# A change to a kernel

A Trainium2 kernel in Tile. Each change is traced through the code before it is run; then its result is given, and at the end why.

## The inputs

The reference program's inputs, by name, type and shape:

~~~text
x: float32 [32, 64, 128]
ctx_1024: float32 [32, 1601, 128]
mask_BxS2_bk0: bool [32, 1601]
L0_xattn_ln_x_g: float32 [128]
L0_xattn_ln_x_b: float32 [128]
L0_xattn_ln_l_g: float32 [128]
L0_xattn_ln_l_b: float32 [128]
L0_xattn_Wq: float32 [128, 1024]
L0_xattn_Wkv: float32 [128, 2048]
L0_xattn_Wout: float32 [1024, 128]
L0_xattn_ln_o_g: float32 [128]
L0_xattn_ln_o_b: float32 [128]
L0_attn_Wq: float32 [128, 128]
L0_attn_bq: float32 [128]
L0_attn_Wk: float32 [128, 128]
L0_attn_bk: float32 [128]
L0_attn_Wv: float32 [128, 128]
L0_attn_bv: float32 [128]
L0_attn_Wo: float32 [128, 128]
L0_attn_bo: float32 [128]
L0_attn_slopes: float32 [16]
L0_ffn_clip_x: float32 [1]
L0_ffn_clip_down: float32 [1]
L0_ffn_w_gate: float32 [352, 128]
L0_ffn_w_up: float32 [352, 128]
L0_ffn_w_down: float32 [128, 352]
~~~

## The kernel

This version passes the check below.

~~~python
from contextlib import ExitStack
from dataclasses import replace
import concourse.bass as bass
import concourse.tile as tile
from concourse import bass_isa, mybir
from concourse._compat import with_exitstack
FP = mybir.dt.float32
U8 = mybir.dt.uint8
I32 = mybir.dt.int32
AF = mybir.ActivationFunctionType
ALU = mybir.AluOpType
AX = mybir.AxisListType
PSUM = bass.MemoryType.PSUM
P = 128
D = 128
B = 32
SL = 64
NP = B // 2
S2 = 1601
SW = 448
CAPS = [448] * 9 + [320] * 8 + [192] * 7 + [64] * 8
H = 16
E = 64
HD = D // H
FI = 352
EPS = 1e-5
BIG = 1e30
MAGIC = 12582912.0
QMAX = 127.0
@with_exitstack
def perceiver_layer(
    ctx: ExitStack,
    tc: tile.TileContext,
    x, context, mask,
    ln_x_g, ln_x_b, ln_l_g, ln_l_b, wq, wkv, wout, ln_o_g, ln_o_b,
    swq, sbq, swk, sbk, swv, sbv, swo, sbo, slopes,
    clip_x, clip_down, w_gate, w_up, w_down,
    out,
):
    nc = tc.nc
    const = ctx.enter_context(tc.tile_pool(name="const", bufs=1))
    prep = ctx.enter_context(tc.tile_pool(name="prep", bufs=1, side="right"))
    early = ExitStack()
    look = early.enter_context(tc.tile_pool(name="look", bufs=1, side="right"))
    small = ctx.enter_context(tc.tile_pool(name="small", bufs=4))
    ps_s = ctx.enter_context(tc.tile_pool(name="ps_s", bufs=3, space=PSUM))
    ps_t = ctx.enter_context(tc.tile_pool(name="ps_t", bufs=2, space=PSUM))
    ps_m = ctx.enter_context(tc.tile_pool(name="ps_m", bufs=3, space=PSUM))
    def bank_t():
        return ps_t.tile([P, 512], FP, tag="t", name="bank_t")
    def bank_m():
        return ps_m.tile([P, 512], FP, tag="m", name="bank_m")
    def bank_s():
        return ps_s.tile([P, 512], FP, tag="s", name="bank_s")
    def piece(eng, shape, src, name, pool=prep, dtype=FP):
        r = pool.tile(shape, dtype, name=name, tag=name)
        eng.dma_start(out=r, in_=src)
        return r
    heads = wkv.rearrange("d (k c f) -> d k c f", k=2, f=P)
    mk = piece(nc.sync, [B, S2], mask, "mk", look, dtype=U8)
    wq_sb = piece(nc.sync, [P, 8, P], wq.rearrange("d (c f) -> d c f", f=P), "wq_sb", look)
    wk_sb = piece(nc.sync, [P, 8, P], heads[:, 0], "wk_sb", look)
    def row(ap, n=D, name=None):
        return piece(nc.scalar, [P, n], ap.partition_broadcast(P), name, const)
    gl_r, bl_r = row(ln_l_g, name="gl_r"), row(ln_l_b, name="bl_r")
    gx_r, bx_r = row(ln_x_g, name="gx_r"), row(ln_x_b, name="bx_r")
    sw_sb = prep.tile([P, 4, D], FP, name="sw_sb")
    for j, w in enumerate((swq, swk, swv, swo)):
        nc.scalar.dma_start(out=sw_sb[:, j, :], in_=w)
    wv_sb = piece(nc.scalar, [P, 8, P], heads[:, 1], "wv_sb")
    wout_sb = piece(nc.scalar, [P, 8, D], wout.rearrange("(c f) d -> f c d", f=P), "wout_sb")
    sbq_c = piece(nc.scalar, [P, 1], sbq.unsqueeze(1), "sbq_c", const)
    sbk_c = piece(nc.scalar, [P, 1], sbk.unsqueeze(1), "sbk_c", const)
    slo_r = row(slopes, H, name="slo_r")
    sbv_r, sbo_r = row(sbv, name="sbv_r"), row(sbo, name="sbo_r")
    go_r, bo_r = row(ln_o_g, name="go_r"), row(ln_o_b, name="bo_r")
    ones = const.tile([P, P], FP, name="ones")
    nc.vector.memset(ones, 1.0)
    free = const.tile([P, P], FP, name="free")
    nc.vector.tensor_tensor_scan(free, ones, ones, 0.0, ALU.mult, ALU.add)
    square = const.tile([P, 32], FP, name="square")
    nc.vector.transpose(square, free[:, :32])
    own_p = square[:, :1]
    for g in range(1, 4):
        nc.vector.tensor_scalar_add(
            own_p[32 * g : 32 * g + 32], own_p[32 * g : 32 * g + 32], 32.0 * g
        )
    ident = const.tile([P, P], FP, name="ident")
    nc.vector.tensor_scalar(ident, free, own_p, None, ALU.is_equal)
    mhalf = const.tile([P, NP], FP, name="mhalf")
    nc.gpsimd.memset(mhalf, -0.5)
    order = const.tile([1, B], I32, name="order")
    arm = const.tile([1, 1], I32, name="arm")
    most = look.tile([1, B], FP, name="most")
    for cap in sorted(set(CAPS), reverse=True):
        lo = CAPS.index(cap)
        nc.gpsimd.memset(most[:, lo : lo + CAPS.count(cap)], cap * B + B - 0.5)
    back = look.tile([B, S2], FP, name="back")
    units = ones[:B, :1].to_broadcast([B, S2])
    nc.vector.tensor_tensor_scan(back, units, units, float(S2 + 1), ALU.mult, ALU.subtract)
    need = look.tile([B, 1], FP, name="need")
    nc.vector.tensor_tensor_reduce(
        out=back, in0=mk, in1=back, scale=1.0, scalar=0.0,
        op0=ALU.mult, op1=ALU.max, accum_out=need,
    )
    key = look.tile([B, 1], FP, name="key")
    nc.vector.tensor_scalar(key, need, float(B), own_p[:B], ALU.mult, ALU.add)
    bt = bank_t()
    nc.tensor.transpose(bt[:1, :B], key, ident[:B, :B])
    left = look.tile([1, B], FP, name="left")
    nc.vector.tensor_scalar_add(left, bt[:1, :B], -1.0)
    rank = look.tile([1, B], FP, name="rank")
    for r in range(0, B, 8):
        nc.vector.max(out=rank[:, r : r + 8], in_=left)
        if r + 8 < B:
            nc.vector.match_replace(
                out=left, in_to_replace=rank[:, r : r + 8], in_values=left, imm_value=-1.0
            )
    nc.vector.tensor_copy(order, rank)
    nc.vector.tensor_single_scalar(order, order, B - 1, op=ALU.bitwise_and)
    over = look.tile([1, B], FP, name="over")
    nc.vector.tensor_tensor(over, rank, most, ALU.is_gt)
    far = look.tile([1, 1], FP, name="far")
    nc.vector.tensor_reduce(far, over, AX.X, ALU.max)
    nc.vector.tensor_tensor(arm, far, over[:, :1], ALU.add)
    def batch(t, u, engine=mybir.EngineType.SP):
        r = t if u == 0 else B - 1 - t
        return nc.values_load(
            order[:, r : r + 1], engines=[engine], min_val=0, max_val=B - 1,
            skip_runtime_bounds_check_because="five bits of an integer",
        )
    x1 = const.tile([P, NP, D], FP, name="x1")
    def per_tile(st, n):
        return st.unsqueeze(2).to_broadcast([P, n, D])
    def per_col(r, n):
        return r.unsqueeze(1).to_broadcast([P, n, D])
    def normalise(dst, src, n, sq, eng):
        mean = small.tile([P, n], FP, tag=f"mean{n}", name="mean")
        nc.vector.tensor_reduce(mean, src, AX.X, ALU.add)
        nc.vector.tensor_scalar_mul(mean, mean, 1.0 / D)
        eng.tensor_tensor(dst, src, per_tile(mean, n), ALU.subtract)
        nc.scalar.activation(sq, dst, AF.Square)
        rstd = small.tile([P, n], FP, tag=f"rstd{n}", name="rstd")
        nc.vector.tensor_reduce(rstd, sq, AX.X, ALU.add)
        nc.vector.tensor_scalar(rstd, rstd, 1.0 / D, EPS, ALU.mult, ALU.add)
        nc.gpsimd.tensor_tensor(rstd, rstd, mhalf[:, :n], ALU.pow)
        eng.tensor_tensor(dst, dst, per_tile(rstd, n), ALU.mult)
    def affine(dst, n, g, b, eng):
        eng.tensor_tensor(dst, dst, per_col(g, n), ALU.mult)
        eng.tensor_tensor(dst, dst, per_col(b, n), ALU.add)
    turn = [0]
    def evacuate(dst, src):
        turn[0] ^= 1
        if turn[0]:
            nc.scalar.copy(dst, src)
        else:
            nc.vector.tensor_copy(dst, src)
    def transposed(dst, srcs, copy=None):
        n = len(srcs)
        w = srcs[0].shape[0]
        bt = bank_t().rearrange("p (j c) -> p j c", c=P)
        for j, s in enumerate(srcs):
            nc.tensor.transpose(bt[:, j, :w], s, ident[:w, :w])
        (copy or evacuate)(dst, bt[:, :n, :w])
    a_sb = const.tile([P, H, D], FP, name="a_sb")
    b_sb = const.tile([P, H, D], FP, name="b_sb")
    swT = const.tile([P, 4, D], FP, name="swT")
    wqT = look.tile([P, 8, D], FP, name="wqT")
    wkT = look.tile([P, 8, D], FP, name="wkT")
    wvT = prep.tile([P, 8, D], FP, name="wvT")
    def turn_weight(dst, src, c, copy=None):
        transposed(dst[:, c : c + 4, :], [src[:, c + j, :] for j in range(4)], copy)
    def head_products(dst, left, right, scale, g):
        for par in range(2):
            pm = bank_m().rearrange("p (j c) -> p j c", c=D)
            rows = slice(E * par, E * par + E)
            for j in range(4):
                nc.tensor.matmul(
                    pm[:, j, :],
                    lhsT=left[rows, 4 * g + j, :],
                    rhs=right[rows, 4 * g + j, :],
                    start=True,
                    stop=True,
                )
            view = dst.rearrange("p (g j r) c -> p g r j c", g=2, r=2)[:, g, par]
            nc.scalar.mul(view, pm, scale)
    for g in range(2):
        turn_weight(wqT, wq_sb, 4 * g, nc.scalar.copy)
        turn_weight(wkT, wk_sb, 4 * g, nc.vector.tensor_copy)
        head_products(a_sb, wqT, wkT, E ** -0.5, g)
    blk8 = const.tile([P, H // 2], FP, name="blk8")
    sbkx = const.tile([P, H // 2], FP, name="sbkx")
    bias = const.tile([P, H, SL], FP, name="bias")
    def late_constants(k):
        if k == 0:
            for c in (0, 4):
                turn_weight(wvT, wv_sb, c)
        elif k < 3:
            head_products(b_sb, wvT, wout_sb, 1.0, k - 1)
        else:
            turn_weight(swT, sw_sb, 0)
            blk = small.tile([P, H], FP, tag="blk", name="blk")
            nc.vector.tensor_reduce(
                blk, ident.rearrange("p (h d) -> p h d", d=HD), AX.X, ALU.add
            )
            nc.vector.tensor_tensor(blk8, blk[:, : H // 2], blk[:, H // 2 :], ALU.add)
            nc.vector.tensor_scalar(sbkx, blk8, sbk_c, None, ALU.mult)
            dist = small.tile([P, SL], FP, tag="dist", name="dist", bufs=1)
            for r in range(2):
                half = slice(r * SL, (r + 1) * SL)
                nc.vector.tensor_scalar(
                    dist[half], free[half, :SL], own_p[half], float(r * SL),
                    ALU.subtract, ALU.add,
                )
            nc.vector.tensor_tensor(
                bias,
                dist.unsqueeze(1).to_broadcast([P, H, SL]),
                slo_r.unsqueeze(2).to_broadcast([P, H, SL]),
                ALU.mult,
            )
    widths = [min(P, FI - c * P) for c in range((FI + P - 1) // P)]
    NC = len(widths)
    guT = const.tile([P, 2, FI], FP, name="guT")
    dnT = const.tile([P, NC, D], FP, name="dnT")
    x3 = const.tile([P, NP, D], FP, name="x3")
    tops = const.tile([P, NP], FP, name="tops")
    magic = const.tile([P, 1], FP, name="magic")
    nc.gpsimd.memset(magic, -MAGIC)
    clips = []
    for k, clip in enumerate((clip_x, clip_down)):
        c = piece(nc.scalar, [P, 1], clip.partition_broadcast(P), f"clip{k}", const)
        clips.append(c)
    def clip_scales():
        for c in clips:
            nc.scalar.activation(c, c, AF.Exp, scale=-1.0)
            nc.vector.tensor_scalar(c, c, QMAX, QMAX, ALU.mult, ALU.add)
            nc.vector.reciprocal(c, c)
    def ffn_weight(pool, k, c):
        if k < 2:
            w, n = widths[c], D
            src = (w_gate, w_up)[k][c * P : c * P + w, :]
        else:
            w, n = P, FI
            src = w_down
        nat = pool.tile([P, FI], FP, tag="nat", name=f"nat{k}{c}", bufs=1)
        nc.sync.dma_start(out=nat[:w, :n], in_=src)
        nat = nat[:w, :n]
        s = small.tile([P, 1], FP, tag="ws", name="ws")
        nc.vector.tensor_reduce(s[:w], nat, AX.X, ALU.max, apply_absolute_value=True)
        nc.vector.tensor_scalar_mul(s[:w], s[:w], 1.0 / QMAX)
        rs = small.tile([P, 1], FP, tag="wrs", name="wrs")
        nc.vector.reciprocal(rs[:w], s[:w])
        nc.gpsimd.tensor_scalar(nat, nat, rs[:w], QMAX, ALU.mult, ALU.min)
        nc.gpsimd.tensor_scalar(nat, nat, -QMAX - 1.0, MAGIC, ALU.max, ALU.add)
        nc.gpsimd.tensor_scalar(nat, nat, MAGIC, s[:w], ALU.subtract, ALU.mult)
        if k < 2:
            transposed(guT[:, k, c * P : c * P + w].unsqueeze(1), [nat])
        else:
            for j, wj in enumerate(widths):
                bt = bank_t()
                nc.tensor.transpose(bt[:wj, :D], nat[:, j * P : j * P + wj], ident)
                evacuate(dnT[:wj, j, :], bt[:wj, :D])
    def attention(actx, name, caps):
        keep = actx.enter_context(tc.tile_pool(name=f"keep{name}", bufs=1))
        two = actx.enter_context(tc.tile_pool(name=f"two{name}", bufs=2))
        narrow = max(caps) <= SW
        def cap(t, u):
            return caps[t if u == 0 else B - 1 - t]
        def shape(t, u):
            nt, rest = divmod(cap(t, u) - SL, P)
            return nt, rest, [P] * (1 + nt) + [rest] * (rest > 0), SL + cap(t, u)
        n_max = [max(len(shape(t, u)[2]) for t in range(NP)) for u in range(2)]
        k_max = [max(shape(t, u)[3] for t in range(NP)) for u in range(2)]
        NX, NA = (3, 2) if narrow else (1, 1)
        xns = [
            [keep.tile([P, n_max[u], D], FP, name=f"xn{u}_{i}", tag=f"xn{u}_{i}") for i in range(NX)]
            for u in range(2)
        ]
        addends = [
            [keep.tile([P, k_max[u]], FP, name=f"ad{u}_{i}", tag=f"ad{u}_{i}") for i in range(NA)]
            for u in range(2)
        ]
        vxs = [
            keep.tile([P, H // 2, 2, 2, HD + 1], FP, name=f"vx{i}", tag=f"vx{i}") for i in range(2)
        ]
        lat = [slice(u * SL, (u + 1) * SL) for u in range(2)]
        tok = [lat[1], lat[0]]
        for u in range(2):
            for x_ in xns[u]:
                nc.gpsimd.memset(x_[lat[u], 0, :], 0.0)
                if not narrow:
                    nc.gpsimd.memset(x_[:, n_max[u] - 1, :], 0.0)
            for a_ in addends[u]:
                nc.gpsimd.memset(a_[:, lat[u]], 0.0)
        def clear_values():
            for i in range(2):
                nc.gpsimd.memset(vxs[i], 0.0)
                for r in range(2):
                    nc.gpsimd.memset(vxs[i][r * SL : (r + 1) * SL, :, :, r, HD:], 1.0)
        masks, lns, lnTs, xTs, qTs, oTs, probs, pTs = {}, {}, {}, {}, {}, {}, {}, {}
        def load_x(t, u):
            nc.sync.dma_start(
                out=x1[lat[u], t, :],
                in_=x[bass.ds(batch(t, u), 1)].rearrange("b i d -> (b i) d"),
            )
        def load(t, u):
            r = xns[u][t % NX]
            nt, rest, _, _ = shape(t, u)
            first = S2 - cap(t, u)
            b = batch(t, u)
            rows = context[bass.ds(b, 1)].rearrange("b s d -> (b s) d")
            nc.sync.dma_start(out=r[tok[u], 0, :], in_=rows[first : first + SL])
            lo = first + SL
            if nt:
                nc.sync.dma_start(
                    out=r[:, 1 : 1 + nt, :],
                    in_=rows[lo : lo + nt * P].rearrange("(p n) d -> p n d", n=nt),
                )
            if rest:
                nc.sync.dma_start(out=r[:rest, 1 + nt, :], in_=rows[S2 - rest :])
            m = two.tile([P, cap(t, u)], U8, tag=f"mask{u}", name=f"mask{t}_{u}")
            nc.sync.dma_start(
                out=m,
                in_=mask[bass.ds(b, 1)].rearrange("b s -> (b s)")[first:].partition_broadcast(P),
            )
            masks[t, u] = m
        def rstd_of(mv, n, twice=False):
            rstd = small.tile([P, n], FP, tag=f"rstd{n}{name}", name="rstd")
            nc.vector.tensor_scalar(
                rstd, mv[:, :, 1], 1.0 + EPS if twice else 1.0, EPS * EPS if twice else EPS,
                ALU.mult, ALU.add,
            )
            nc.gpsimd.tensor_tensor(rstd, rstd, mhalf[:, :n], ALU.pow)
            return rstd
        def latents(t):
            n = two.tile([P, D], FP, tag="ln", name=f"ln{t}")
            norm1(n, x1[:, t, :], twice=True)
            nc.vector.tensor_tensor(n, n, gl_r, ALU.mult)
            nc.vector.tensor_tensor(n, n, bl_r, ALU.add)
            lns[t] = n
        def latents_T(t):
            lnT = two.tile([P, P], FP, tag="lnT", name=f"lnT{t}")
            transposed(lnT.unsqueeze(1), [lns[t]], nc.scalar.copy)
            lnTs[t] = lnT
        def prepare(t, u):
            nt, rest, tiles, sk = shape(t, u)
            n_all = len(tiles)
            xn = xns[u][t % NX][:, :n_all]
            st = small.tile([P, n_max[u], 6], FP, tag=f"st{name}{u}", name="st")
            mv = small.tile([P, n_max[u], 2], FP, tag=f"mv{name}{u}", name="mv")
            for n in range(n_all):
                nc.vector.bn_stats(out=st[:, n, :], in_=xn[:, n, :])
                nc.vector.bn_aggr(out=mv[:, n, :], in_=st[:, n, :])
            rstd = rstd_of(mv[:, :n_all], n_all)
            shift = small.tile([P, n_max[u]], FP, tag=f"shift{name}{u}", name="shift")
            nc.vector.scalar_tensor_tensor(
                shift[:, :n_all], mv[:, :n_all, 0], -1.0, rstd, ALU.mult, ALU.mult
            )
            for n in range(n_all):
                nc.scalar.activation(
                    xn[:, n, :], xn[:, n, :], AF.Identity,
                    bias=shift[:, n : n + 1], scale=rstd[:, n : n + 1],
                )
            affine(xn, n_all, gx_r, bx_r, nc.vector)
            nc.gpsimd.tensor_copy(xn[lat[u], 0, :], lns[t][lat[u]])
            m, ad = masks.pop((t, u)), addends[u][t % NA]
            lo, hi = SL, SL + nt * P
            nc.gpsimd.tensor_scalar(
                ad[:, tok[u]], m[:, :SL], BIG, -BIG, ALU.mult, ALU.add
            )
            if nt:
                nc.gpsimd.tensor_scalar(
                    ad[:, P : P + nt * P].rearrange("q (n p) -> q n p", p=P),
                    m[:, lo:hi].rearrange("q (p n) -> q n p", n=nt),
                    BIG, -BIG, ALU.mult, ALU.add,
                )
            if rest:
                nc.gpsimd.tensor_scalar(
                    ad[:, P + nt * P : sk], m[:, hi:], BIG, -BIG, ALU.mult, ALU.add
                )
        def keys_T(t, u):
            nt, rest, _, sk = shape(t, u)
            xn = xns[u][t % NX]
            xT = two.tile(
                [P, k_max[u]], FP, tag=f"xT{u}", name=f"xT{t}_{u}", bufs=2 if narrow else 1
            )
            view = xT[:, : (1 + nt) * P].rearrange("p (n c) -> p n c", c=P)
            for n in range(0, 1 + nt, 4):
                e = min(n + 4, 1 + nt)
                transposed(view[:, n:e, :], [xn[:, j, :] for j in range(n, e)], nc.scalar.copy)
            if rest:
                transposed(xT[:, (1 + nt) * P :].unsqueeze(1), [xn[:rest, 1 + nt, :]])
            xTs[t, u] = xT
        def queries(t, h4):
            if h4 == 0:
                qTs[t] = two.tile([P, 2, H, SL], FP, tag="qT", name=f"qT{t}")
            pm = bank_m()
            for j in range(4):
                nc.tensor.matmul(
                    pm[:, j * P : (j + 1) * P], lhsT=a_sb[:, h4 + j, :], rhs=lnTs[t],
                    start=True, stop=True,
                )
            nc.scalar.copy(
                qTs[t][:, :, h4 : h4 + 4, :].rearrange("p u h i -> p h u i"),
                pm.rearrange("p (h u i) -> p h u i", h=4, u=2),
            )
        def logits(t, c, us):
            den = small.tile([P, len(us)], FP, tag=f"den{name}", name="den")
            for i, u in enumerate(us):
                sk = shape(t, u)[3]
                w = qTs[t][:, u, 2 * c : 2 * c + 2, :].rearrange("p h i -> p (h i)")
                s = two.tile(
                    [P, k_max[u]], FP, tag=f"s{u}" if narrow else "s", name=f"s{t}_{u}_{c}",
                    bufs=4 if narrow else 2,
                )[:, :sk]
                pieces = [(k, min(k + 512, sk)) for k in range(0, sk, 512)]
                low = small.tile([P, len(pieces)], FP, tag=f"low{name}{u}", name="low")
                for j, (k, e) in enumerate(pieces):
                    ps = bank_s()
                    nc.tensor.matmul(
                        ps[:, : e - k], lhsT=w, rhs=xTs[t, u][:, k:e], start=True, stop=True
                    )
                    nc.vector.tensor_tensor_reduce(
                        out=s[:, k:e], in0=ps[:, : e - k], in1=addends[u][t % NA][:, k:e],
                        scale=-1.0, scalar=3e38 if j == 0 else low[:, j - 1 : j],
                        op0=ALU.add, op1=ALU.min, accum_out=low[:, j : j + 1],
                    )
                nc.scalar.activation(
                    s, s, AF.Exp, bias=low[:, len(pieces) - 1 :], scale=-1.0,
                    accum_out=den[:, i : i + 1],
                )
                probs[t, u, c] = s
            rden = small.tile([P, len(us)], FP, tag=f"rden{name}", name="rden")
            nc.vector.reciprocal(rden, den)
            for i, u in enumerate(us):
                s = probs[t, u, c]
                nc.vector.tensor_scalar_mul(s, s, rden[:, i : i + 1])
        def turned(t, c, u):
            nt, rest, tiles, _ = shape(t, u)
            n_all = len(tiles)
            odd = c % 2
            if not odd:
                pTs[t, u, c] = two.tile(
                    [P, n_max[u], 2, P], FP, tag=f"pT{u}" if narrow else "pT",
                    name=f"pT{t}_{u}_{c}", bufs=2 if narrow else 1,
                )
            pT = pTs[t, u, c - odd]
            if 2 * n_all <= 4:
                if odd:
                    bt = bank_t()[:, : 2 * n_all * P].rearrange("p (n o c) -> p n o c", o=2, c=P)
                    for o in range(2):
                        s = probs.pop((t, u, c - 1 + o))
                        for n in range(n_all):
                            nc.tensor.transpose(
                                bt[:, n, o, :], s[:, n * P : (n + 1) * P], ident
                            )
                    nc.scalar.copy(pT[:, :n_all], bt)
                return
            s = probs.pop((t, u, c))
            for n in range(0, 1 + nt, 4):
                e = min(n + 4, 1 + nt)
                bt = bank_t().rearrange("p (j c) -> p j c", c=P)
                for j in range(n, e):
                    nc.tensor.transpose(bt[:, j - n, :], s[:, j * P : (j + 1) * P], ident)
                nc.scalar.copy(pT[:, n:e, odd, :], bt[:, : e - n, :])
            if rest:
                bt = bank_t()
                nc.tensor.transpose(bt[:rest, :P], s[:, (1 + nt) * P :], ident)
                evacuate(pT[:rest, 1 + nt, odd, :], bt[:rest, :P])
        def attend(t, c, u):
            if t not in oTs:
                oTs[t] = two.tile(
                    [P, H, 2, SL], FP, tag="oT", name=f"oT{t}", bufs=2 if narrow else 1
                )
            pT = pTs.pop((t, u, c))
            po = bank_m()
            xn = xns[u][t % NX]
            tiles = shape(t, u)[2]
            for n, k in enumerate(tiles):
                nc.tensor.matmul(
                    po[:, : 2 * P], lhsT=xn[:k, n, :],
                    rhs=pT[:k, n].rearrange("p o c -> p (o c)"),
                    start=(n == 0), stop=(n == len(tiles) - 1),
                )
            nc.vector.tensor_copy(
                oTs[t][:, 2 * c : 2 * c + 4, u, :],
                po[:, : 2 * P].rearrange("p (h i) -> p h i", i=SL),
            )
        def norm1(dst, src, twice=False):
            st = small.tile([P, 1, 6], FP, tag="st1", name="st1")
            nc.vector.bn_stats(out=st[:, 0, :], in_=src)
            mv = small.tile([P, 1, 2], FP, tag="mv1", name="mv1")
            nc.vector.bn_aggr(out=mv[:, 0, :], in_=st[:, 0, :])
            rstd = rstd_of(mv, 1, twice)
            nc.vector.tensor_scalar(dst, src, mv[:, 0, 0:1], rstd, ALU.subtract, ALU.mult)
        own = {}
        def project(t, part, parts=2):
            if part == 0:
                own[t] = bank_m()
            pm, oT = own[t], oTs[t]
            for h in range(H // parts * part, H // parts * (part + 1)):
                nc.tensor.matmul(
                    pm[:, :D], lhsT=oT[:, h].rearrange("p u i -> p (u i)"), rhs=b_sb[:, h, :],
                    start=(h == 0), stop=(h == H - 1),
                )
            if part < parts - 1:
                return
            oTs.pop(t)
            o = two.tile([P, D], FP, tag="o", name=f"o{t}")
            norm1(o, pm[:, :D])
            nc.vector.tensor_tensor(o, o, go_r, ALU.mult)
            nc.vector.tensor_tensor(o, o, bo_r, ALU.add)
            nc.vector.tensor_tensor(x1[:, t, :], x1[:, t, :], o, ALU.add)
            xl = two.tile([P, D], FP, tag="xl", name=f"xl{t}")
            norm1(xl, x1[:, t, :])
            own[t] = xl
        def self_T(t):
            xlT = two.tile([P, 2, 2, SL], FP, tag="xlT", name=f"xlT{t}")
            bt = bank_t()
            nc.tensor.transpose(bt[:, :P], own[t], ident)
            nc.scalar.copy(
                xlT,
                bt[:, :P].rearrange("p (u i) -> p u i", u=2).unsqueeze(2)
                .to_broadcast([P, 2, 2, SL]),
            )
            own[t] = xlT
        def self_qkv(t):
            xlT = own[t]
            pm = bank_m()
            nc.tensor.matmul(pm[:, :P], lhsT=swT[:, 0, :], rhs=xlT[:, :, 0, :], start=True, stop=True)
            nc.tensor.matmul(pm[:, P : 2 * P], lhsT=swT[:, 1, :], rhs=xlT[:, :, 0, :], start=True, stop=True)
            pv = pm[:, 2 * P :]
            for u in range(2):
                nc.tensor.matmul(
                    pv[:, u * D : (u + 1) * D],
                    lhsT=xlT[:, u].rearrange("p r i -> p (r i)"),
                    rhs=swT[:, 2, :], start=True, stop=True,
                )
            q = two.tile([P, P], FP, tag="q", name=f"q{t}")
            nc.vector.tensor_scalar(q, pm[:, :P], sbq_c, HD ** -0.5, ALU.add, ALU.mult)
            kx = two.tile([P, 2, H // 2, SL], FP, tag="kx", name=f"kx{t}")
            for h in range(H // 2):
                nc.scalar.activation(
                    kx[:, :, h, :], pm[:, P : 2 * P].rearrange("p (u k) -> p u k", u=2),
                    AF.Identity, bias=sbkx[:, h : h + 1], scale=blk8[:, h : h + 1],
                )
            for r in range(2):
                half = slice(r * SL, (r + 1) * SL)
                nc.vector.tensor_tensor(
                    vxs[t % 2][half, :, :, r, :HD],
                    pv[half].rearrange("p (u j r d) -> p r j u d", u=2, r=2, d=HD)[:, r],
                    sbv_r[half].rearrange("p (j r d) -> p r j d", r=2, d=HD)[:, r]
                    .unsqueeze(2).to_broadcast([SL, H // 2, 2, HD]),
                    ALU.add,
                )
            own[t] = q, kx
        def self_softmax(t):
            q, kx = own[t]
            ps = [bank_s(), bank_s()]
            for g in range(2):
                half = slice(g * SL, (g + 1) * SL)
                for u in range(2):
                    nc.tensor.matmul(
                        ps[g][u * SL : (u + 1) * SL, :],
                        lhsT=q[half, u * SL : (u + 1) * SL],
                        rhs=kx[half, u].rearrange("p h k -> p (h k)"),
                        start=True, stop=True,
                    )
            p = two.tile([P, H, SL], FP, tag="p", name=f"p{t}", bufs=1)
            stat = small.tile([P, H], FP, tag="stat", name="stat")
            for g in range(2):
                hs = slice(g * 8, g * 8 + 8)
                nc.vector.tensor_tensor(
                    p[:, hs], ps[g].rearrange("p (h k) -> p h k", k=SL), bias[:, hs], ALU.add
                )
                nc.vector.tensor_reduce(stat[:, hs], p[:, hs], AX.X, ALU.max)
                nc.vector.tensor_tensor(
                    p[:, hs], p[:, hs],
                    stat[:, hs].unsqueeze(2).to_broadcast([P, 8, SL]), ALU.subtract,
                )
                nc.scalar.activation(p[:, hs], p[:, hs], AF.Exp)
            own[t] = p
        def self_pT(t):
            pf = own[t].rearrange("p h k -> p (h k)")
            pT = two.tile([P, H // 2, P], FP, tag="spT", name=f"spT{t}", bufs=1)
            for j in range(0, H // 2, 4):
                transposed(
                    pT[:, j : j + 4, :],
                    [pf[:, (j + i) * P : (j + i + 1) * P] for i in range(4)],
                    nc.scalar.copy,
                )
            own[t] = pT
        def self_values(t):
            pT = own[t]
            W = 4 * (HD + 1)
            pc = bank_m()
            for j in range(H // 2):
                nc.tensor.matmul(
                    pc[:, j * W : (j + 1) * W],
                    lhsT=pT[:, j, :], rhs=vxs[t % 2][:, j].rearrange("p u r d -> p (u r d)"),
                    start=True, stop=True,
                )
            cx = two.tile([P, D], FP, tag="cx", name=f"cx{t}")
            rs = small.tile([P, H // 2, 2], FP, tag="rs", name="rs")
            for u in range(2):
                half = slice(u * SL, (u + 1) * SL)
                mine = pc[half, : H // 2 * W].rearrange(
                    "p (j u r d) -> p u j r d", u=2, r=2, d=HD + 1
                )[:, u]
                nc.vector.reciprocal(rs[half], mine[:, :, :, HD])
                nc.vector.tensor_tensor(
                    cx[half].rearrange("p (j r d) -> p j r d", r=2, d=HD),
                    mine[:, :, :, :HD],
                    rs[half].unsqueeze(3).to_broadcast([SL, H // 2, 2, HD]),
                    ALU.mult,
                )
            own[t] = cx
        def self_cT(t):
            cT = two.tile([P, P], FP, tag="cT", name=f"cT{t}")
            transposed(cT.unsqueeze(1), [own[t]], nc.scalar.copy)
            own[t] = cT
        def self_out(t):
            po = bank_m()
            nc.tensor.matmul(po[:, :D], lhsT=own.pop(t), rhs=swT[:, 3, :], start=True, stop=True)
            o = two.tile([P, D], FP, tag="so", name=f"so{t}")
            nc.vector.tensor_tensor(o, po[:, :D], sbo_r, ALU.add)
            nc.vector.tensor_tensor(x1[:, t, :], x1[:, t, :], o, ALU.add)
            norm1(x3[:, t, :], x1[:, t, :])
            nc.vector.tensor_reduce(
                tops[:, t : t + 1], x3[:, t, :], AX.X, ALU.max, apply_absolute_value=True
            )
        if narrow:
            steps = [(t, c, (0, 1)) for t in range(NP) for c in range(H // 2)]
        else:
            steps = [(t, c, (u,)) for t in range(NP) for u in range(2) for c in range(H // 2)]
        CH = len(steps) // NP
        later = {}
        def at(step, f, *args):
            later.setdefault(step, []).append((f, args))
        for i, (t, c, us) in enumerate(steps):
            for u in us:
                at(i + 2, turned, t, c, u)
                if c % 2:
                    at(i + 3 + (u if narrow else 0), attend, t, c - 1, u)
        for t in range(NP):
            s0, e = CH * t, CH * (t + 1)
            chain = (4, 5, 7, 8, 10, 13, 14, 15, 16) if narrow else (4, 5, 9, 10, 12, 16, 17, 18, 19)
            if narrow and t == NP - 1:
                for i in range(4):
                    at(s0 + 5 + 2 * i, project, t, i, 4)
            else:
                at(e + chain[0], project, t, 0)
                at(e + chain[1], project, t, 1)
            for k, f in zip(
                chain[2:],
                (self_T, self_qkv, self_softmax, self_pT, self_values, self_cT, self_out),
            ):
                at(e + k, f, t)
            if t + 1 < NP:
                wait = 0 if narrow else 6
                at(s0 + wait, latents, t + 1)
                at(s0 + wait + 2, latents_T, t + 1)
                for i in range(4):
                    at(e - 6 + i if not narrow else e - 5 + i, queries, t + 1, 4 * i)
            if narrow:
                for u in range(2):
                    if t + 1 < NP:
                        at(s0 + 1 + 2 * u, prepare, t + 1, u)
                        at(s0 + 5 + u, keys_T, t + 1, u)
                    if t + 2 < NP:
                        at(s0 + 5, load_x, t + 2, u)
                        at(s0 + 5, load, t + 2, u)
            else:
                for u in range(2):
                    if t + 1 < NP:
                        at(s0 + 2, load_x, t + 1, u)
                    if (t, u) != (NP - 1, 1):
                        nxt = (t + u, 1 - u)
                        at(s0 + 8 * u + 3, load, *nxt)
                        at(s0 + 8 * u + 5, prepare, *nxt)
                        at(s0 + 8 * u + 6, keys_T, *nxt)
        for k in range(4):
            at(1 + k, late_constants, k)
        at(1, clear_values)
        at(CH + 1, clip_scales)
        for i, kc in enumerate([(k, c) for k in range(2) for c in range(NC)] + [(2, 0)]):
            at(CH + 2 + 2 * i, ffn_weight, two, *kc)
        start = [(0, 0), (0, 1)] if narrow else [(0, 0)]
        for u in range(2):
            load_x(0, u)
        for t, u in start:
            load(t, u)
        if narrow:
            for u in range(2):
                load_x(1, u)
                load(1, u)
        latents(0)
        latents_T(0)
        for i in range(4):
            queries(0, 4 * i)
        for t, u in start:
            prepare(t, u)
            keys_T(t, u)
        for i in range(max(later) + 1):
            if i < len(steps):
                logits(*steps[i])
            for f, args in later.get(i, ()):
                f(*args)
    early.close()
    which = nc.values_load(
        arm, min_val=0, max_val=2, skip_runtime_bounds_check_because="a sum of two booleans"
    )
    for k in tc.Switch(which, 3):
        with ExitStack() as actx:
            attention(actx, "abc"[k], (CAPS, [SW] * B, [S2] * B)[k])
    with ExitStack() as fctx:
        ff = fctx.enter_context(tc.tile_pool(name="ff", bufs=1))
        fw = fctx.enter_context(tc.tile_pool(name="fw", bufs=2))
        def act_scale(top, cl, name):
            mx = ff.tile([P, 1], FP, name=f"mx_{name}", tag=f"mx_{name}")
            nc.vector.tensor_reduce(mx, top, AX.X, ALU.max)
            s = ff.tile([P, 1], FP, name=f"s_{name}", tag=f"s_{name}")
            nc.gpsimd.partition_all_reduce(s, mx, P, bass_isa.ReduceOp.max)
            nc.vector.tensor_tensor(s, s, cl, ALU.mult)
            rs = ff.tile([P, 1], FP, name=f"rs_{name}", tag=f"rs_{name}")
            nc.vector.reciprocal(rs, s)
            return s, rs
        def rounded(dst, src, rs):
            nc.vector.tensor_scalar(dst, src, rs, QMAX, ALU.mult, ALU.min)
            nc.vector.tensor_scalar(dst, dst, -QMAX - 1.0, MAGIC, ALU.max, ALU.add)
        s_x, rs_x = act_scale(tops, clips[0], "x")
        TB = 512
        NB = NP * P // TB
        hT = [
            ff.tile([P, NC, TB], FP, name=f"hT{i}", tag=f"hT{i}") for i in range(NB)
        ]
        mxs = ff.tile([P, NB * NC], FP, name="mxs")
        nc.gpsimd.memset(mxs, 0.0)
        for i in range(NB):
            xi = x3[:, 4 * i : 4 * i + 4, :]
            rounded(xi, xi, rs_x)
            xqT = fw.tile([P, 4, P], FP, tag="xqT", name="xqT")
            transposed(
                xqT, [xi[:, j, :] for j in range(4)],
                lambda dst, src: nc.scalar.activation(dst, src, AF.Identity, bias=magic),
            )
            rhs = xqT.rearrange("p t c -> p (t c)")
            for c, w in enumerate(widths):
                ps = [bank_s(), bank_s()]
                for k in range(2):
                    nc.tensor.matmul(
                        ps[k][:w, :], lhsT=guT[:, k, c * P : c * P + w], rhs=rhs,
                        start=True, stop=True,
                    )
                h = hT[i][:w, c, :]
                sg = fw.tile([P, TB], FP, tag="sg", name="sg")
                nc.scalar.activation(sg[:w], ps[0][:w, :], AF.Silu, scale=s_x[:w])
                nc.vector.scalar_tensor_tensor(
                    h, ps[1][:w, :], s_x[:w], sg[:w], ALU.mult, ALU.mult
                )
                nc.vector.tensor_reduce(
                    mxs[:w, i * NC + c : i * NC + c + 1], h, AX.X, ALU.max,
                    apply_absolute_value=True,
                )
        s_h, rs_h = act_scale(mxs, clips[1], "h")
        for i in range(NB):
            for c, w in enumerate(widths):
                h = hT[i][:w, c, :]
                rounded(h, h, rs_h[:w])
                nc.scalar.activation(h, h, AF.Identity, bias=magic[:w])
            for j in range(4):
                t = 4 * i + j
                pm = bank_m()
                for c, w in enumerate(widths):
                    nc.tensor.matmul(
                        pm[:, :D], lhsT=hT[i][:w, c, j * P : (j + 1) * P], rhs=dnT[:w, c, :],
                        start=(c == 0), stop=(c == NC - 1),
                    )
                y = fw.tile([P, D], FP, tag="y", name="y", bufs=8)
                nc.vector.scalar_tensor_tensor(
                    y, pm[:, :D], s_h, x1[:, t, :], ALU.mult, ALU.add
                )
                for u, q in enumerate((nc.sync, nc.scalar)):
                    engine = (mybir.EngineType.SP, mybir.EngineType.Activation)[u]
                    dst = out[bass.ds(batch(t, u, engine), 1)].rearrange("b i d -> (b i) d")
                    dst = replace(dst, dep_tracking_offset=(2 * t + u) * SL * D)
                    q.dma_start(out=dst, in_=y[u * SL : (u + 1) * SL, :])
_INS = [
    "x", "ctx_1024", "mask_BxS2_bk0",
    "L0_xattn_ln_x_g", "L0_xattn_ln_x_b", "L0_xattn_ln_l_g", "L0_xattn_ln_l_b",
    "L0_xattn_Wq", "L0_xattn_Wkv", "L0_xattn_Wout", "L0_xattn_ln_o_g", "L0_xattn_ln_o_b",
    "L0_attn_Wq", "L0_attn_bq", "L0_attn_Wk", "L0_attn_bk", "L0_attn_Wv", "L0_attn_bv",
    "L0_attn_Wo", "L0_attn_bo", "L0_attn_slopes",
    "L0_ffn_clip_x", "L0_ffn_clip_down", "L0_ffn_w_gate", "L0_ffn_w_up", "L0_ffn_w_down",
]
_OUTS = [((B, SL, D), "float32")]
def kernel(**inputs):
    import numpy as _np
    import concourse.bacc as _bacc
    import concourse.tile as _tile
    from concourse import mybir as _mybir
    from concourse.bass_utils import run_bass_kernel_spmd as _run
    nc = _bacc.Bacc("TRN2", target_bir_lowering=False, num_devices=1)
    arrays, args = {}, []
    for name in _INS:
        a = _np.ascontiguousarray(inputs[name])
        arrays[f"in_{name}_dram"] = a
        args.append(nc.dram_tensor(f"in_{name}_dram", a.shape, _mybir.dt.from_np(a.dtype), kind="ExternalInput").ap())
    for i, (shape, dtype) in enumerate(_OUTS):
        dt = _mybir.dt.from_np(_np.dtype(dtype))
        args.append(nc.dram_tensor(f"out_{i}_dram", shape, dt, kind="ExternalOutput").ap())
    with _tile.TileContext(nc) as tc:
        perceiver_layer(tc, *args)
    r = _run(nc, [arrays], core_ids=[0])
    got = tuple(r.results[0][f"out_{i}_dram"] for i in range(len(_OUTS)))
    return got[0]
~~~

## The check

Each version is built for the chip and then run in the instruction-level simulator with its race detector on. The run must end, and the outputs must be finite and agree with the reference within bounds. A version can fail by a data race, a semaphore race, a deadlock, NaN or inf, wrong values, a read of memory that it has not written, or a refusal by the build. The simulator fills memory that was never written with NaN and refuses most reads of bytes that still belong to an earlier tile. Tile gives a tile its slot at its first write; tiles of one tag take their slots in the order in which the code first writes them, while other ready work may be reordered; a deadlock over slots is found when the kernel is built. The race detector takes semaphore waits and drains, with what follows from them, as order. Queue order serves between TensorE's matmuls and transposes, except in the row-tile case below; on another engine it does not order a compute instruction's write after an earlier compute instruction's read, whatever the distance. It also counts as data races, when nothing orders them, two engines on one PSUM bank and 32-partition quadrant, reads included; two matmuls from different row tiles of one tiling mode into one bank and quadrant; and two Pool instructions in which different Q7 cores both read or both write the same 16 partitions, the cores being counted from each operand's start partition. A wait on an engine's compute instruction covers its earlier compute instructions. Most reads of SBUF or PSUM bytes last written under another tensor's name are refused, padding included.

## Change 1, to the kernel above

~~~diff
--- before.py
+++ after.py
@@ -711,7 +711,7 @@
         arm, min_val=0, max_val=2, skip_runtime_bounds_check_because="a sum of two booleans"
     )
     for k in tc.Switch(which, 3):
-        with ExitStack() as actx:
+        with ExitStack() as actx, tc.manual_schedule(engines={mybir.EngineType.PE}):
             attention(actx, "abc"[k], (CAPS, [SW] * B, [S2] * B)[k])
     with ExitStack() as fctx:
         ff = fctx.enter_context(tc.tile_pool(name="ff", bufs=1))
~~~

### Trace

1. The diff has one hunk. The `with` opening each arm of `tc.Switch(which, 3)` gains `tc.manual_schedule(engines={mybir.EngineType.PE})`. No tile, tag, shape, index or bank is renamed. It touches the order of TensorE instructions inside the three arms "a", "b" and "c"; Vector, Scalar, Pool and the DMA queues stay with the scheduler. The definition of `manual_schedule` is not printed; its name and argument are read as holding TensorE to code order inside the arm.

2. What can code order on one engine break? Operands and semaphores are still tracked, and TensorE in code order respects every data dependence. The remaining question is slots: whether a TensorE instruction must wait for a slot whose release needs a TensorE instruction written later. All three arms are built, whichever the mask selects, so each one counts.

3. Arm "a", CAPS. `max(caps) <= SW` gives `narrow` true. The largest sk is 64 + 448 = 512, so `pieces` has one entry. Tag `s{u}` has `bufs=4`. At step i `logits(i)` runs before the `later` list, which holds `turned` of step i-2. The largest tiles have nt = 3, n_all = 4, so `2 * n_all` is 8 and each s is popped by its own `turned`: three live tiles, four slots. For the small ones, caps 64 with n_all 1 or 192 with n_all 2, an even c is kept until the odd call. At `logits` c+2 with c odd the live tiles are c-1, c, c+1, c+2: four in four slots. This fits in code order.

4. Arm "a", bank m. `own[t] = bank_m()` is held from part 0 to the last part of `project`, up to six steps for the last t. `attend` and `queries` take a bank and release it by a copy on another engine. One bank held out of three leaves two turning over, so code order proceeds. Arm "b" has sk = 512 throughout and the same counts.

5. Arm "c": caps are all 1601, so `narrow` is false. Here nt, rest = divmod(1537, 128) = 12, 1; n_all = 14; sk = 1665. `pieces` is (0,512), (512,1024), (1024,1536), (1536,1665): four. The s tile has `tag=f"s{u}" if narrow else "s"` and `bufs=4 if narrow else 2`, hence tag "s" with two slots.

6. First trips by hand in arm "c". Step 0: `logits` writes s_0 in slot 0. Step 1: `logits` writes s_1 in slot 1; the `later` list of step 1 has no `turned`. Step 2: `logits(*steps[2])` comes first, and only afterwards `turned` of step 0, put there by `at(i + 2, turned, t, c, u)`. The first write of s_2 is the `tensor_tensor_reduce` of piece 0 on Vector, and it needs the slot of s_0. That slot is released after the last reads of s_0, which are `nc.tensor.transpose(bt[:, j - n, :], s[...], ident)` and the `rest` transpose in `turned`.

7. Can TensorE reach those transposes in code order? Before them stand the four matmuls of `logits` step 2, each into a fresh `bank_s()`, and `ps_s` has `bufs=3`. The matmuls for pieces 0, 1 and 2 take the three banks once step 1's reads have freed them. The matmul for piece 3 needs the bank of piece 0, whose reader is the `tensor_tensor_reduce` of piece 0. That one waits for s_0's slot, as found in step 6. So matmul 3 waits on the Vector reduce, the reduce on the transposes of s_0, and those sit behind matmul 3 in TensorE order. The cycle is closed.

8. Does the unchanged version meet the same cycle? There TensorE work may be reordered: the transposes of s_0 depend only on s_0, finished in step 0, so they can go ahead of matmul 3. That freedom is what the two-slot tag lives on, and the change removes it. Vector's freedom to reorder does not help, since the reduce lacks a slot and not a turn.

9. Remaining place: oT in arm "c" has one buffer, and `attend` of t+1 at step e+4 stands before `project` at e+4 and e+5. Its copy waits while holding one m bank and `project` holds another; a third remains. This is secondary to step 7.

10. Weighing: the cycle is met at step 2 of arm "c" on every schedule that holds TensorE to code order, and a slot deadlock is found at the build. Arms "a" and "b" look sound. The residual doubt is the unseen meaning of `manual_schedule`. The forecast is a deadlock.

Verdict before the run: it deadlocks (chance of passing: 9 in 100).

### Result

The version deadlocked.

~~~text
DeadlockException: Deadlock detected!
Tile nat01_18358 (needed by I-18359, InstDMACopy from kernel.py::246) is waiting for a slot of tag 'nat' of pool 'twoc' (bufs=1); all of that tag's slots are held by nat00_18224.
Tile s0_0_2_17080 (needed by I-17084, InstCustomDveAnt from kernel.py::423) is waiting for a slot of tag 's' of pool 'twoc' (bufs=2); all of that tag's slots are held by s0_0_0_17024, s0_0_1_17043.
Tile bank_s_17091 (needed by I-17092, InstMatmult from kernel.py::420) is waiting for a slot of tag 's' of pool 'ps_s' (bufs=3); all of that tag's slots are held by bank_s_17082, bank_s_17085, bank_s_17088.
If the tiles on a line above must be live at the same time, raise bufs= for their tag or give some of them another tag.
  line 812, in kernel: with _tile.TileContext(nc) as tc:
~~~

## Trying a fix

Step 7 of the trace found this cycle: `s0_0_2` lacks a slot of the two of tag `s` in `twoc`, held by `s0_0_0` and `s0_0_1`, and its later matmul lacks one of the three `ps_s` banks. The fix puts the transposes of `s0_0_0` before `logits` of step 2 in code.

~~~diff
--- before.py
+++ after.py
@@ -640,10 +640,10 @@
         for i, (t, c, us) in enumerate(steps):
             for u in us:
-                at(i + 2, turned, t, c, u)
+                at(i + (2 if narrow else 1), turned, t, c, u)
                 if c % 2:
-                    at(i + 3 + (u if narrow else 0), attend, t, c - 1, u)
+                    at(i + (3 + u if narrow else 2), attend, t, c - 1, u)
         for t in range(NP):
             s0, e = CH * t, CH * (t + 1)
-            chain = (4, 5, 7, 8, 10, 13, 14, 15, 16) if narrow else (4, 5, 9, 10, 12, 16, 17, 18, 19)
+            chain = (4, 5, 7, 8, 10, 13, 14, 15, 16) if narrow else (3, 4, 9, 10, 12, 16, 17, 18, 19)
             if narrow and t == NP - 1:
                 for i in range(4):
~~~

In arm "c", `turned` of step i-2 now precedes `logits` of step i, so two `s` slots suffice. `attend` also moves up one step and still precedes the next even `turned`, which needs the single `pT`. `project` moves with it, keeping at least one `bank_m` free while the single `oT` is awaited. No space is added and `manual_schedule` stays on all arms. The remaining risk is another slot cycle later in arm "c"; `nat` looks like a consequence. Chance of passing: 85 in 100.

The patched version passed the check.

The run confirms that the three changed lines together build with TensorE ordered in every arm and pass; none was tested alone, so the `chain` line is not proven necessary, and nothing was run on a chip. The patch cures the fault. It gives up one step of distance in arm "c" between `logits` and the transposes that read its result. A third slot for tag "s" there is another place, if SBUF has room.

## Why change 1 failed

When TensorE is held to code order, everything that frees a slot through TensorE must be written before any TensorE instruction that directly or indirectly waits for that slot. The rule comes from the finite slots of a tag together with one engine's fixed order; that the scope imposes this order is read from its name, and the runs fit the reading.

Before the change the scheduler could move the transposes ahead of the blocked matmul, so filing `turned` two steps late was harmless. The `nat` line was a consequence: its holder is released only after a transpose that stands later on TensorE, and it went away without an edit to `ffn_weight`.

On a chip. The build stops while the instructions are being ordered, so no program exists and nothing reaches a chip.

The trace in hindsight. Steps 6 and 7 decided it, and the message bears them out.

A phrase of step 8 is false. It says the transposes "depend only on s_0"; they also read `ident` and need a `bank_t` slot. No `ps_t` line appears in the message.

Step 2 rested on the reading of `manual_schedule` that step 1 took from its name; the result fits it. The patched version builds with all three arms ordered and leaves the steps of arms "a" and "b" as they were, which bears out steps 3 and 4. It also builds arm "c" past step 2, with `attend` and `project` both one step earlier and so in the relation that step 9 describes; no fault showed there. The trace did not foresee the `nat` line.

To carry over. When a change holds one engine to code order, count for every arm, the unused ones too, whether an instruction on that engine waits, directly or through another engine, for a slot that only a later instruction of the same engine frees. Here two "s" slots, four pieces and three banks decided it, and writing the freeing transposes one step earlier, with `attend` and `project` moved along, removed that cycle.
